# A change to a kernel

A Trainium2 kernel in raw Bass. Each change is traced through the code before it is run; then its result is given, and at the end why.

## The inputs

From the reference program:

~~~python
kernel_name = 'mk_flamingo_gated_d4_seqx_r4_c07a69'
~~~

The reference program's inputs, by name, type and shape:

~~~text
x: float32 [32, 112, 256]
ctx_1024: float32 [32, 375, 256]
mask_BxS2_bk0: bool [32, 375]
mask_BxSxS2_fk0: float32 [32, 112, 375]
mask_BxS2_bf1: bool [32, 375]
mask_BxSxS2_ik1: int32 [32, 112, 375]
g_xattn: float32 [4]
g_ffn: float32 [4]
L0_xattn_Wq: float32 [256, 256]
L0_xattn_bq: float32 [256]
L0_xattn_Wk: float32 [256, 256]
L0_xattn_bk: float32 [256]
L0_xattn_Wo: float32 [256, 256]
L0_xattn_bo: float32 [256]
L0_ffn_Wr: float32 [256, 8]
L0_ffn_norm_w: float32 [8, 256]
L0_ffn_Wg: float32 [8, 256, 512]
L0_ffn_Wu: float32 [8, 256, 512]
L0_ffn_Wd: float32 [8, 512, 256]
L0_ffn_f_norm: float32 [256]
L0_ffn_fWg: float32 [256, 128]
L0_ffn_fWu: float32 [256, 128]
L0_ffn_fWd: float32 [128, 256]
L1_ffn_ew: float32 [6, 3]
L1_ffn_act_w: float32 [6]
L1_ffn_We: float32 [20, 256, 256]
L1_ffn_be: float32 [20, 256]
L1_ffn_Wq: float32 [6, 256, 256]
L1_ffn_Wk: float32 [6, 256, 256]
L1_ffn_Wv: float32 [6, 256, 256]
L1_ffn_Wo: float32 [6, 256, 256]
L1_ffn_ln_g: float32 [256]
L1_ffn_ln_b: float32 [256]
L2_xattn_Wq: float32 [256, 256]
L2_xattn_bq: float32 [256]
L2_xattn_Wk: float32 [256, 256]
L2_xattn_bk: float32 [256]
L2_xattn_Wv: float32 [256, 256]
L2_xattn_bv: float32 [256]
L2_xattn_Wo: float32 [256, 256]
L2_xattn_bo: float32 [256]
L2_ffn_ternary_weight: int32 [256, 256]
L2_ffn_bias: float32 [256]
L2_ffn_act_scale: float32 []
L3_xattn_gamma: float32 [256]
L3_xattn_beta: float32 [256]
L3_ffn_router_w: float32 [8, 256]
L3_ffn_router_b: float32 [8]
L3_ffn_expert_weights: float32 [8, 256, 256]
~~~

## The kernel

This version passes the check below. Parts that the changes do not touch are left out, as marked.

~~~python
import concourse.bass as bass
from concourse import mybir
from itertools import count as counter
F32 = mybir.dt.float32
U32 = mybir.dt.uint32
I32 = mybir.dt.int32
U8 = mybir.dt.uint8
ALU = mybir.AluOpType
ACT = mybir.ActivationFunctionType
AX = mybir.AxisListType
B, S, D, L = 32, 112, 256, 375
P = 128
DC = D // P
# ... lines 14 to 23 left out
def sem(nc, name):
    return nc.alloc_semaphore(f"{name}_{next(SERIAL)}")
# ... lines 26 to 79 left out
def opening_constants(k, w, o, s, pool):
# ... lines 81 to 84 left out
    pool.memset(k.half[:, :], 0.5)
# ... lines 86 to 153 left out
def first_attention(k, m, t):
    nc = k.nc
    CT, XR, AHEAD, LAG = 4, 4, 10, 3
    with nc.cleanup_on_exit():
# ... lines 158 to 166 left out
        w.ctx_t_loaded = [sem(nc, f"ctx_t{j}_loaded") for j in range(CT)]
# ... lines 168 to 186 left out
        LOGITS, PLACES = (k.ps[0:S, ATT, 256 + i * G * E:256 + (i + 1) * G * E] for i in range(2))
# ... lines 188 to 192 left out
        ctx_loaded = [sem(nc, f"ctx{j}_loaded") for j in range(NB)]
# ... lines 194 to 199 left out
        with nc.Block() as block:
            @block.sync
            def _(sp):
                opening_loads(k, w, o, sp)
                sp.wait_ge(o.s["zeros_ready"], 1)
                for j in range(CT, B):
# ... lines 206 to 212 left out
                    if 2 * CT < j <= 2 * CT + E:
# ... lines 214 to 216 left out
                    if j == 2 * NB + E:
# ... lines 218 to 224 left out
            def _(pool):
# ... lines 226 to 250 left out
                def scatter(j):
                    g, turn = divmod(j - 20, G)
# ... lines 253 to 261 left out
                for j in range(B):
# ... lines 263 to 266 left out
                    if j == 4:
                        pool.iota(m.iota_i[:, :], pattern=[[1, E]], base=0, channel_multiplier=0).then_inc(m.s["iota_ready"], 1)
                        pool.iota(m.base_i[:, :], pattern=[[CAPACITY, E]], base=0, channel_multiplier=0).then_inc(m.s["iota_ready"], 1)
# ... lines 270 to 272 left out
                    n, turn = divmod(j - 8, HB)
# ... lines 274 to 289 left out
            def _(dve):
# ... lines 291 to 309 left out
                def mask_scores(j):
                    u, v = j % 2, j % LAG
                    dve.wait_ge(s["scores_done"], j + 1)
                    dve.wait_ge(s["masks_done"], j + 1)
                    if j >= LAG:
                        dve.wait_ge(s["probs_transposed"], j - LAG + 1)
                    dve.tensor_tensor_reduce(out=probs[:, v, :], in0=k.ps[0:S, SCORE + u, 0:L], in1=add[:, u, :], scale=1.0, scalar=BIG,
                                             op0=ALU.add, op1=ALU.min, accum_out=neg_top[:, v:v + 1]).then_inc(s["logits_done"], 1)
# ... lines 318 to 336 left out
                for j in range(B + LAG + 1):
# ... lines 338 to 352 left out
                    if j < B:
                        mask_scores(j)
# ... lines 355 to 369 left out
                    g, turn = divmod(j - 22, G)
# ... lines 371 to 384 left out
            def _(act):
# ... lines 386 to 418 left out
                def copy_xt(b):
                    act.wait_ge(t.s["transposed"], b + 1)
                    act.wait_ge(s["xn_transposed"], min(b + TOKENS + 3, B))
                    n, i = divmod(b, HB)
# ... lines 423 to 455 left out
            def _(pe):
# ... lines 457 to 484 left out
                def transpose_probs(j):
                    u = j % 2
                    pe.wait_ge(s["probs_done"], j + 1)
                    if j:
                        pe.wait_ge(s["probs_t_copied"], j)
                    for r in range(KC):
                        mm = pe.transpose(k.ps[0:KR, PT, r * S:(r + 1) * S], probs[:, j % LAG, r * KR:(r + 1) * KR], k.ident[0:S, 0:S])
                    mm.then_inc(s["probs_transposed"], 1)
# ... lines 493 to 500 left out
                def token_logits(b):
                    g, i = divmod(b, G)
                    n, at = divmod(b, HB)
# ... lines 504 to 509 left out
                    for c in range(DC):
                        mm = pe.matmul(LOGITS[:, i * E:(i + 1) * E], t.xr_t[n][:, c, at * S:(at + 1) * S], m.wr[:, c, :], start=c == 0, stop=c == DC - 1)
                    mm.then_inc(t.s["logits_done"], 1)
                def attend(j):
                    u = j % 2
                    if j < NB:
                        pe.wait_ge(k.ctx_first[j], 16)
                    else:
                        pe.wait_ge(ctx_loaded[j % NB], 16 * (j // NB))
                    pe.wait_ge(s["probs_t_copied"], j + 1)
                    if j:
                        pe.wait_ge(s["att_copied"], j)
                    for a in range(DC):
                        for r in range(KC):
                            mm = pe.matmul(k.ps[:, ATT, a * S:(a + 1) * S], k.ctx_sb[0:KR, j % NB, r, a * P:(a + 1) * P], probs_t[:, u, r, :],
                                           start=r == 0, stop=r == KC - 1)
                    mm.then_inc(s["att_done"], 1)
# ... lines 527 to 540 left out
                for j in range(B + LAG):
# ... lines 542 to 562 left out
                    if 0 <= j - 2 < B:
                        attend(j - 2)
# ... lines 565 to 611 left out
def routed_pieces(j):
    first = j * S
    out = []
    while first < (j + 1) * S:
        t, p = divmod(first, P)
# ... lines 617 to 623 left out
def routed_storage(k, r):
# ... lines 625 to 631 left out
    r.tiles_loaded = [sem(nc, f"tiles{h}_loaded") for h in range(B // NB)]
# ... lines 633 to 655 left out
def masked_storage(k, e):
# ... lines 657 to 661 left out
    e.ctx_t_loaded = [sem(nc, f"ctx_t{j}_loaded") for j in range(MASKED_CT)]
    e.mask_loaded = [sem(nc, f"mask{j}_loaded") for j in range(MASKED_MR)]
# ... lines 664 to 685 left out
def masked_attention(k, r, e):
# ... lines 687 to 691 left out
    with nc.cleanup_on_exit():
# ... lines 693 to 714 left out
        ctx_loaded = [sem(nc, f"ctx{j}_loaded") for j in range(NB)]
        with nc.Block() as block:
# ... lines 717 to 763 left out
            def _(dve):
# ... lines 765 to 770 left out
                def mask_scores(j):
                    u, v = j % 2, j % LAG
                    dve.wait_ge(s["scores_done"], j + 1)
                    dve.wait_ge(s["add_done"], j + 1)
                    if j >= 2:
                        dve.wait_ge(s["logits_done"], j - 1)
                    dve.scalar_tensor_tensor(kept[:, u, :], add[:, u, :], 0.0, k.ps[0:S, SCORE + u, 0:L], ALU.is_equal, ALU.mult).then_inc(s["kept_done"], 1)
                    dve.wait_ge(s["kept_done"], j + 1)
                    if j >= LAG:
                        dve.wait_ge(s["probs_transposed"], j - LAG + 1)
                    dve.tensor_tensor_reduce(out=probs[:, v, :], in0=kept[:, u, :], in1=add[:, u, :], scale=1.0, scalar=BIG,
                                             op0=ALU.add, op1=ALU.min, accum_out=neg_top[:, v:v + 1]).then_inc(s["logits_done"], 1)
# ... lines 783 to 809 left out
                for j in range(B + LAG + 1):
                    if j < B:
                        mask_scores(j)
# ... lines 813 to 887 left out
            def _(pe):
# ... lines 889 to 905 left out
                def transpose_probs(j):
                    u = j % 2
                    pe.wait_ge(s["probs_done"], j + 1)
                    if j >= 2:
                        pe.wait_ge(s["probs_t_copied"], j - 1)
                    for r in range(KC):
                        mm = pe.transpose(k.ps[0:KR, PT + u, r * S:(r + 1) * S], probs[:, j % LAG, r * KR:(r + 1) * KR], k.ident[0:S, 0:S])
                    mm.then_inc(s["probs_transposed"], 1)
                def attend(j):
                    u = j % 2
                    if j >= NB:
                        pe.wait_ge(ctx_loaded[j % NB], 16 * (j // NB))
                    pe.wait_ge(s["probs_t_copied"], j + 1)
                    if j >= 2:
                        pe.wait_ge(s["o_centred"], j - 1)
                    for r in range(KC):
                        mm = pe.matmul(k.ps[0:S, OUT + u, 0:D], probs_t[:, u, r, :], k.ctx_sb[0:KR, j % NB, r, :], start=r == 0, stop=r == KC - 1)
                    mm.then_inc(s["att_done"], 1)
                transpose_xn(0)
                for j in range(B + LAG):
# ... lines 926 to 936 left out
                    if 0 <= j - 2 < B:
                        attend(j - 2)
# ... lines 939 to 945 left out
NODES, HEADS, HD = 6, 8, D // 8
EDGES = 20
PAIR = 2
PS = PAIR * S
# ... lines 950 to 952 left out
def searched_edges():
    first = 0
    out = []
    for c in range(NODES):
        sources = min(c + 1, 5)
        start = c - sources
        out.append(((first + sources - 1, c), (first, start + 1), (first + sources // 2, start + sources // 2 + 1)))
        first += sources
    return out
def searched_storage(k, net):
    nc = k.nc
    net.wq, net.wqh, net.wkh, net.wv, net.wo = (sb(nc, name, [P, NODES, DC, D], F32) for name in ("wq", "wqh", "wkh", "wv", "wo"))
    net.bqh, net.bkh, net.bv, net.bo = (sb(nc, name, [P, NODES, DC], F32) for name in ("bqh", "bkh", "bv", "bo"))
    net.gamma = sb(nc, "gamma", [S, D], F32)
    net.beta = sb(nc, "beta", [S, D], F32)
    net.ew = sb(nc, "ew", [P, NODES * 3], F32)
    net.act_w = sb(nc, "act_w", [P, NODES], F32)
    net.be = sb(nc, "be", [P, EDGES, DC], F32)
    net.be_s = sb(nc, "be_s", [P, NODES, 3, DC], F32)
# ... lines 972 to 975 left out
    net.raw_loaded = [sem(nc, f"raw{c}_loaded") for c in range(NODES)]
    edges = searched_edges()
    def load_raw(sp, n):
        c, i = divmod(n, 5)
# ... lines 980 to 983 left out
E, F, F4, TOP_K, CAPACITY = 8, 512, 128, 2, 1024
# ... lines 985 to 987 left out
HB = G // GH
HS = HB * S
ROWS = E * CAPACITY
TILES = 4
UR = TILES * P
# ... lines 993 to 998 stand in the diff
    w.fwu = sb(nc, "fwu", [P, DC, F4], F32)
    w.fwd = sb(nc, "fwd", [P, D], F32)
    w.f_norm = sb(nc, "f_norm", [P, DC], F32)
    w.wr = sb(nc, "wr", [P, DC, E], F32)
    w.norm = sb(nc, "norm", [P, E, DC], F32)
    w.iota_i = sb(nc, "iota_i", [S, E], I32)
    w.base_i = sb(nc, "base_i", [S, E], I32)
    w.iota = sb(nc, "iota", [S, E], F32)
    w.base = sb(nc, "base", [S, E], F32)
    w.counts = sb(nc, "counts", [S, E], F32)
# ... lines 1009 to 1011 left out
    w.rstd = sb(nc, "rstd", [S, B], F32)
    w.r_inv = sb(nc, "r_inv", [S, B], F32)
    w.xr_scale = sb(nc, "xr_scale", [S, B], F32)
    w.fetch_at = sb(nc, "fetch_at", [S, TOP_K, B], U32)
    w.coef = sb(nc, "coef", [S, TOP_K, B], F32)
# ... lines 1017 to 1022 stand in the diff
def expert_slot(k, w):
    w.wg.append(sb(k.nc, "wg", [P, DC, F], F32))
    w.wu.append(sb(k.nc, "wu", [P, DC, F], F32))
    w.wd.append(sb(k.nc, "wd", [P, FC, D], F32))
def token_half_scales(k, w, pool, n):
# ... lines 1028 to 1032 left out
def token_sizes(k, w, pool, g):
    cut = slice(g * G, (g + 1) * G)
    pool.wait_ge(w.s["vars_scaled"], GH * (g + 1))
    pool.tensor_tensor(w.r_inv[:, cut], w.var_eps[:, cut], k.half[0:S, 0:G], ALU.pow).then_inc(w.s["sizes_done"], 1)
# ... lines 1037 to 1045 left out
def routing_storage(k, w, net):
# ... lines 1047 to 1049 left out
    t.xr = [home[0:S].rearrange("p n c d -> p (n c) d")[:, 0:G, :] for home in homes]
    spare = net.wo[:, :, :, :].rearrange("p n c d -> p (n c d)")
    rests = [home[:, :, :, :].rearrange("p n c d -> p (n c d)")[:, G * D:G * D + DC * HS] for home in homes]
# ... lines 1053 to 1065 left out
    t.logits = piece(G, E)
    t.top = piece(G)
    t.exps = piece(G, E)
    t.total = piece(G)
    t.probs = piece(G, E)
# ... lines 1071 to 1073 left out
    t.route = piece(TOP_K, G, E)
    t.routes = piece(G, E)
    t.group_count = piece(E)
    t.place = piece(G, E)
    t.late = piece(G, E)
    t.picked = piece(2, TOP_K, G, E)
# ... lines 1080 to 1087 left out
    assert taken[0] <= NODES * DC * D
# ... lines 1089 to 1099 left out
def token_norm(k, w, t, dve, x):
    g, j = divmod(x, G)
    dve.wait_ge(w.s["xr_scales_done"], x // HB + 1)
    dve.tensor_scalar(t.xr[g][:, j, :], k.x_sb[:, x, :], w.mean_var[:, x, 0:1], w.xr_scale[:, x:x + 1], ALU.subtract, ALU.mult).then_inc(t.s["normed"], 1)
def token_shift(k, w, t, dve, g, at):
# ... lines 1105 to 1107 left out
    dve.tensor_tensor(t.logits, at.rearrange("p (g e) -> p g e", g=G), each(w.r_inv[:, cut], E), ALU.mult).then_inc(t.s["logits_taken"], 1)
    dve.wait_ge(t.s["logits_taken"], g + 1)
    linked(t, dve, dve.tensor_reduce(t.top, t.logits, AX.X, ALU.max))
    dve.tensor_tensor(t.logits, t.logits, each(t.top, E), ALU.subtract).then_inc(t.s["logits_read"], 1)
# ... lines 1112 to 1114 left out
def token_pick(k, w, t, dve, g):
# ... lines 1116 to 1118 left out
    linked(t, dve, dve.tensor_tensor(t.probs, t.exps, each(t.total, E), ALU.mult))
# ... lines 1120 to 1126 left out
    for r in range(TOP_K):
        ins = dve.tensor_tensor(t.route[:, r, :, :], w.iota[:, :].unsqueeze(1).broadcast_to([S, G, E]), each(t.best_f[:, :, r], E), ALU.is_equal)
# ... lines 1129 to 1132 left out
def token_places(k, w, t, pe, g, at):
# ... lines 1134 to 1137 left out
    pe.matmul(at.rearrange("p (g e) -> p g e", g=G), k.ones[0:S, 0:S], w.counts[:, :].unsqueeze(1).broadcast_to([S, G, E]), start=False, stop=False)
    for j in range(G - 1):
        mm = pe.matmul(at[:, (j + 1) * E:G * E].rearrange("p (g e) -> p g e", e=E), k.ones[0:S, 0:S],
                       t.routes[:, j, :].unsqueeze(1).broadcast_to([S, G - 1 - j, E]), start=False, stop=j == G - 2)
    mm.then_inc(t.s["places_done"], 1)
def token_rows(k, w, t, dve, g, at):
# ... lines 1144 to 1146 left out
    ins = dve.scalar_tensor_tensor(t.place, place_ps, float(CAPACITY - 1), w.base[:, :].unsqueeze(1).broadcast_to([S, G, E]), ALU.min, ALU.add)
# ... lines 1148 to 1156 left out
def token_scatter(k, t, pool, g, n):
    j, r = divmod(n, TOP_K)
# ... lines 1159 to 1177 left out
def token_self(k, t, dve, x):
    g, j = divmod(x, G)
    at = k.x_sb[:, x, :]
    dve.scalar_tensor_tensor(at, t.xr[g][:, j, :], t.self_gain[:, j:j + 1], at, ALU.mult, ALU.add).then_inc(t.s["self_added"], 1)
def shared_storage(k, q, pad, free):
# ... lines 1183 to 1188 left out
    q.LOGITS = k.ps[0:S, q.LOGITS_BANK, 0:G * E]
    names = "last_transposed last_copied gate_done gated_done up_done hidden_done down_done added"
    q.s = {n: sem(nc, n) for n in names.split()}
LAST = B // G - 1
# ... lines 1193 to 1205 left out
def shared_vectors(k, w, t, q, dve, PLACES):
    s = q.s
    def hide(n):
        g, h = divmod(n, GH)
# ... lines 1210 to 1213 left out
        if g >= 2:
            dve.wait_ge(s["down_done"], HB // 2 * (n - 3))
        dve.tensor_tensor(q.hidden[:, g % 2, h, :], q.gated[:, h, :], k.ps[:, q.UP, 0:HS], ALU.mult).then_inc(s["hidden_done"], 1)
    def add_shared(n):
        g, h = divmod(n, GH)
        for j in range(h * HB, (h + 1) * HB):
            x = k.x_sb[:, g * G + j, :]
            pair, u = divmod(g * G + j, 2)
            if u == 0:
                dve.wait_ge(s["down_done"], pair + 1)
# ... lines 1224 to 1255 left out
def shared_scalars(k, t, q, act):
    s = q.s
    def copy(n):
        h, c = divmod(n, DC)
# ... lines 1260 to 1275 left out
def shared_products(k, w, t, q, pe, PLACES):
    s = q.s
    xr_t = t.xr_t + [q.last_t[:, h, :, :] for h in range(GH)]
    def transpose(n):
        h, c = divmod(n, DC)
# ... lines 1281 to 1291 left out
    def route_rows(h):
# ... lines 1293 to 1295 left out
        for i in range(HB):
            j = h * HB + i
            for c in range(DC):
                mm = pe.matmul(q.LOGITS[:, j * E:(j + 1) * E], q.last_t[:, h, c, i * S:(i + 1) * S], w.wr[:, c, :], start=c == 0, stop=c == DC - 1)
# ... lines 1300 to 1307 left out
        for bank, weights, read, done in ((q.GATE, w.fwg, "gated_done", "gate_done"), (q.UP, w.fwu, "hidden_done", "up_done")):
# ... lines 1309 to 1313 left out
    def down(n):
        g, h = divmod(n, GH)
# ... lines 1316 to 1318 left out
        for p in range(HB // 2):
# ... lines 1320 to 1325 left out
            mm.then_inc(s["down_done"], 1)
# ... lines 1327 to 1347 left out
def run_experts(k, w, net):
    nc = k.nc
    UNITS_E = CAPACITY // UR
    N = E * UNITS_E
    with nc.cleanup_on_exit():
# ... lines 1353 to 1357 left out
        rows_in = [sem(nc, f"rows{u}_in") for u in range(N)]
        rows_out = [sem(nc, f"rows{u}_out") for u in range(N)]
        names = "transposed rows_copied gate_done gated_done up_done hidden_done down_done out_copied"
        s = {n: sem(nc, n) for n in names.split()}
        RT, GATE, UP, DOWN = 0, 2, 4, 6
        with nc.Block() as block:
            @block.sync
            def _(sp):
                for u in range(N + 2):
                    if u < N:
# ... lines 1368 to 1370 left out
                    if u == 1:
                        for e in range(1, EXPERT_RING):
                            load_expert(k, w, sp, e)
                    if u >= 2:
                        sp.wait_ge(s["out_copied"], 2 * (u - 1))
                        sp.dma_start(k.outputs[(u - 2) * UR:(u - 1) * UR, :].rearrange("(p t) d -> p t d", p=P), out[:, u % 2, :, :]).then_inc(rows_out[u - 2], 16)
                    e, last = divmod(u - 1 - UNITS_E, UNITS_E)
# ... lines 1378 to 1383 stand in the diff
                for u in range(N):
                    sp.wait_ge(rows_out[u], 16)
            @block.gpsimd
            def _(pool):
                for t, name in ((net.ew[:, :], "L1_ffn_ew"), (net.act_w[:, :], "L1_ffn_act_w")):
# ... lines 1389 to 1393 left out
                for c, edges in enumerate(searched_edges()):
# ... lines 1395 to 1399 left out
                for c in range(NODES):
# ... lines 1401 to 1403 left out
                pool.wait_ge(net.s["ends_scaled"], 2 * NODES)
                pool.wait_ge(net.s["rows_scaled"], 2)
                pool.wait_ge(net.s["be_scaled"], 3 * NODES)
            @block.scalar
            def _(act):
                def copy_rows(u):
                    if u == 0:
                        act.wait_ge(w.s["norms_loaded"], 16 * E)
# ... lines 1412 to 1414 left out
                    for c in range(DC):
                        ins = act.activation(rows_t[:, u % 2, c, :], k.ps[:, RT + c, :], ACT.Copy, scale=w.norm[:, u // UNITS_E, c:c + 1])
                    ins.then_inc(s["rows_copied"], 1)
                copy_rows(0)
                for n in range(N * FC):
# ... lines 1420 to 1423 left out
                    if n % FC == 2 and n // FC + 1 < N:
                        copy_rows(n // FC + 1)
            @block.vector
            def _(dve):
                def copy_out(u):
                    if u >= 2:
                        dve.wait_ge(rows_out[u - 2], 16)
                    for b in range(2):
                        dve.wait_ge(s["down_done"], 2 * u + b + 1)
                        dve.tensor_copy(out[:, u % 2, 2 * b:2 * b + 2, :], k.ps[:, DOWN + b, :].rearrange("p (t d) -> p t d", t=2)).then_inc(s["out_copied"], 1)
                for n in range(N * FC):
                    u, f = divmod(n, FC)
                    dve.wait_ge(s["gated_done"], n + 1)
                    dve.wait_ge(s["up_done"], n + 1)
                    if u >= 2 and f == 0:
                        dve.wait_ge(s["down_done"], 2 * (u - 1))
# ... lines 1440 to 1442 left out
                copy_out(N - 1)
            @block.tensor
            def _(pe):
# ... lines 1446 to 1453 left out
                def down(u):
                    for t in range(TILES):
                        if t % 2 == 0 and u:
                            pe.wait_ge(s["out_copied"], 2 * (u - 1) + t // 2 + 1)
                        for f in range(FC):
                            if t == 0:
                                pe.wait_ge(s["hidden_done"], u * FC + f + 1)
                            mm = pe.matmul(k.ps[:, DOWN + t // 2, t % 2 * D:(t % 2 + 1) * D], hidden[:, u % 2, f, t * P:(t + 1) * P],
                                           w.wd[u // UNITS_E % EXPERT_RING][:, f, :], start=f == 0, stop=f == FC - 1)
                        if t % 2:
                            mm.then_inc(s["down_done"], 1)
                transpose(0)
                for n in range(N * FC):
                    u, f = divmod(n, FC)
                    e = u // UNITS_E
# ... lines 1469 to 1473 left out
                    for c in range(DC):
                        mm = pe.matmul(k.ps[:, GATE + n % 2, :], w.wg[e % EXPERT_RING][:, c, f * P:(f + 1) * P], rows_t[:, u % 2, c, :], start=c == 0, stop=c == DC - 1)
# ... lines 1476 to 1478 left out
                    for c in range(DC):
                        mm = pe.matmul(k.ps[:, UP + n % 2, :], w.wu[e % EXPERT_RING][:, c, f * P:(f + 1) * P], rows_t[:, u % 2, c, :], start=c == 0, stop=c == DC - 1)
# ... lines 1481 to 1483 left out
                    if f == 1 and u + 1 < N:
                        transpose(u + 1)
                down(N - 1)
def gathered_attention(k, w, net):
    nc = k.nc
    SCALE = D ** -0.5
# ... lines 1490 to 1496 stand in the diff
    with nc.cleanup_on_exit():
        mask_in = sb(nc, "mask_in", [S, MR, 2, L], F32)
        ctx_t = sb(nc, "ctx_t", [P, CT, DC, L], F32)
        fetched = sb(nc, "fetched", [S, FR, TOP_K, D], F32)
        minus_one = sb(nc, "minus_one", [S, 1], F32)
# ... lines 1502 to 1516 left out
        edge_t = sb(nc, "edge_t", [P, EDGE_RING, DC, D], F32)
        XNT, SCORE, PT, OUT, PRODUCT, BIAS = 0, 1, 3, 4, 6, 7
        OUT_BIAS = PRODUCTS * DC
        def product_bank(q):
            return OUT if q < FIRST and q % 2 else PRODUCT
# ... lines 1522 to 1525 left out
        fetch_loaded = [sem(nc, f"fetch{j}_loaded") for j in range(FR)]
        edge_loaded = [sem(nc, f"edge{j}_loaded") for j in range(EDGE_RING)]
        ctx_loaded = [sem(nc, f"ctx{j}_loaded") for j in range(NB)]
        ctx_t_loaded = [sem(nc, f"ctx_t{j}_loaded") for j in range(CT)]
        mask_loaded = [sem(nc, f"mask{j}_loaded") for j in range(MR)]
        with nc.Block() as block:
            @block.sync
            def _(sp):
# ... lines 1534 to 1537 left out
                def load_ctx_t(j):
                    if j >= CT:
                        sp.wait_ge(s["scores_done"], j - CT + 1)
                    sp.dma_start(ctx_t[:, j % CT, :, :], k.ctx_t_dram[j]).then_inc(ctx_t_loaded[j % CT], 16)
                def load_ctx(j):
                    sp.wait_ge(s["att_done"], j - NB + 1)
# ... lines 1544 to 1554 stand in the diff
                    if j % 2 == 0:
                        load_masks(j // 2)
                    load_ctx_t(j)
                    if j >= NB:
                        load_ctx(j)
                for j in range(NB):
# ... lines 1561 to 1586 left out
            def _(dve):
# ... lines 1588 to 1605 left out
                def mask_scores(j):
                    u, v = j % 2, j % LAG
                    dve.wait_ge(s["scores_done"], j + 1)
                    dve.wait_ge(s["keep_done"], j + 1)
                    if j >= 2:
                        dve.wait_ge(s["logits_done"], j - 1)
                    dve.scalar_tensor_tensor(kept[:, u, :], k.ps[0:S, SCORE + u, 0:L], -1.0, keep[:, u, :], ALU.add, ALU.mult).then_inc(s["kept_done"], 1)
                    dve.wait_ge(s["kept_done"], j + 1)
                    dve.wait_ge(s["add_done"], j + 1)
                    if j >= LAG:
                        dve.wait_ge(s["probs_transposed"], j - LAG + 1)
                    dve.tensor_tensor_reduce(out=probs[:, v, :], in0=kept[:, u, :], in1=add[:, u, :], scale=1.0, scalar=BIG,
                                             op0=ALU.add, op1=ALU.min, accum_out=neg_top[:, v:v + 1]).then_inc(s["logits_done"], 1)
# ... lines 1619 to 1634 left out
                def copy_biases():
                    dve.wait_ge(s["products_done"], PRODUCTS)
# ... lines 1637 to 1639 left out
                def add_out_biases():
                    dve.wait_ge(s["out_biases_done"], 1)
                    dve.tensor_tensor(net.bo[:, :, :], k.ps[:, BIAS, OUT_BIAS:OUT_BIAS + NODES * DC].rearrange("p (c a) -> p c a", a=DC), net.be_s[:, :, 0, :],
# ... lines 1643 to 1652 left out
                for j in range(B + LAG + 1):
                    if j < B:
                        mask_scores(j)
# ... lines 1656 to 1671 left out
            def _(act):
# ... lines 1673 to 1703 left out
                def copy_product(q):
                    c, i = divmod(q, 3)
                    act.wait_ge(s["products_done"], q + 1)
                    act.activation((net.wqh, net.wkh, net.wv)[i][:, c, :, :], k.ps[:, product_bank(q), :].rearrange("p (a d) -> p a d", a=DC), ACT.Copy,
# ... lines 1708 to 1711 left out
                for q in range(FIRST):
                    copy_product(q)
                copy_xn(0)
                for j in range(B + LAG):
# ... lines 1716 to 1724 left out
                    if j < HALVES and j % DC == DC - 1:
                        copy_product(j // DC + FIRST)
                act.wait_ge(s["products_copied"], PRODUCTS)
            @block.tensor
            def _(pe):
# ... lines 1730 to 1745 left out
                def transpose_probs(j):
                    pe.wait_ge(s["probs_done"], j + 1)
                    if j >= 1:
                        pe.wait_ge(s["probs_t_copied"], j)
                    for r in range(KC):
                        mm = pe.transpose(k.ps[0:KR, PT, r * S:(r + 1) * S], probs[:, j % LAG, r * KR:(r + 1) * KR], k.ident[0:S, 0:S])
                    mm.then_inc(s["probs_transposed"], 1)
                def attend(j):
                    u = j % 2
                    if j >= NB:
                        pe.wait_ge(ctx_loaded[j % NB], 16 * (j // NB))
                    pe.wait_ge(s["probs_t_copied"], j + 1)
                    if j == 0:
                        pe.wait_ge(s["products_copied"], FIRST)
                    if j >= 2:
                        pe.wait_ge(s["residual_done"], j - 1)
                    for r in range(KC):
                        mm = pe.matmul(k.ps[0:S, OUT + u, 0:D], probs_t[:, u, r, :], k.ctx_sb[0:KR, j % NB, r, :], start=r == 0, stop=r == KC - 1)
                    mm.then_inc(s["att_done"], 1)
                def multiply_half(q, a):
                    c, i = divmod(q, 3)
# ... lines 1767 to 1777 stand in the diff
                        mm = pe.matmul(k.ps[:, BIAS, at:at + 1], raw[:, c, m, a * P:(a + 1) * P], net.be_s[:, c, i, m:m + 1],
                                       start=m == 0, stop=m == DC - 1)
                    if a == DC - 1:
                        mm.then_inc(s["products_done"], 1)
                def multiply_out_biases():
                    pe.wait_ge(s["biases_copied"], 3)
                    for c in range(NODES):
# ... lines 1785 to 1789 left out
                for q in range(FIRST):
# ... lines 1791 to 1793 left out
                for j in range(B + LAG):
# ... lines 1795 to 1800 left out
                    if 0 <= j - 2 < B:
                        attend(j - 2)
                    if j < HALVES:
                        multiply_half(j // DC + FIRST, j % DC)
                    if j == HALVES + 4:
                        multiply_out_biases()
# ... lines 1807 to 1812 stand in the diff
        for _ in range(1, EXPERT_RING):
            expert_slot(k, w)
        run_experts(k, w, net)
H2, HD2 = 16, D // 16
VW = 32
UNIT = 4
UNITS = H2 // UNIT
QSCALE = HD2 ** -0.5
PARITIES = 2
def many_headed_storage(k, m):
# ... lines 1823 to 1832 left out
    m.ctx_t_loaded = [sem(nc, f"ctx_t{j}_loaded") for j in range(2)]
def searched_network(k, w, m):
    nc = k.nc
    edges = searched_edges()
    with nc.cleanup_on_exit():
# ... lines 1838 to 1847 left out
        nodes = sb(nc, "nodes", [P, NODES, DC, NB * S], F32)
        last = sb(nc, "last", [P, 2, DC, PS], F32)
# ... lines 1850 to 1859 left out
        ROUND_ITEMS = NODES * STREAMS
# ... lines 1861 to 1863 left out
        def place(m):
            r, i = divmod(m, ROUND_ITEMS)
# ... lines 1866 to 1870 left out
        def output_slot(c, st, g):
            return last[:, g % 2, :, :] if c == NODES - 1 else node_slot(c + 1, st)
# ... lines 1873 to 1884 left out
        with nc.Block() as block:
# ... lines 1886 to 2097 left out
            def _(pe):
# ... lines 2099 to 2109 left out
                def transpose_final(g):
                    pe.wait_ge(s["node_done"], last_item(g) + 1)
                    for b in range(PAIR):
                        for a in range(DC):
                            mm = pe.transpose(k.ps[0:S, ODD, b * D + a * P:b * D + (a + 1) * P], last[:, g % 2, a, b * S:(b + 1) * S], k.ident[:, :])
# ... lines 2115 to 2146 left out
                def transpose_probs(m, b):
                    pe.wait_ge(s["probs_normed"], m + 1)
                    if m or b:
                        pe.wait_ge(s["probs_t_copied"], PAIR * m + b)
                    for h in range(HEADS):
                        mm = pe.transpose(k.ps[0:S, PT + h // 4, h % 4 * S:(h % 4 + 1) * S],
                                          probs[:, m % 2, h % 4, b * HQ + h // 4, :], k.ident[0:S, 0:S])
                    mm.then_inc(s["probs_transposed"], 1)
# ... lines 2155 to 2183 left out
                def attend(m):
                    pe.wait_ge(s["qh_copied"], min(m + 3, ITEMS))
                    if m:
                        pe.wait_ge(s["att_copied"], m)
                        pe.wait_ge(s["node_done"], m)
                    for b in range(PAIR):
                        pe.wait_ge(s["probs_t_copied"], PAIR * m + b + 1)
                        for h in range(HEADS):
                            rows = slice(h % 4 * HD, (h % 4 + 1) * HD)
                            at = h // 4 * PS + b * S
                            mm = pe.matmul(k.ps[rows, EVEN, at:at + S], v[:, m % 3, b, h * HD:(h + 1) * HD], probs_t[:, b, h, :],
                                           start=True, stop=True)
                    mm.then_inc(s["att_done"], 1)
                for g in range(STREAMS):
                    transpose_input(g)
                for t in range(SLOTS):
# ... lines 2200 to 2217 left out
                    if 0 <= t - 2 < ITEMS:
                        attend(t - 2)
# ... lines 2220 to 2257 left out
def many_headed_attention(k, w, f):
    nc = k.nc
    with nc.cleanup_on_exit():
# ... lines 2261 to 2273 left out
        probs = sb(nc, "probs", [S, 3, UNIT, L], F32)
        neg_top = sb(nc, "neg_top", [S, 3, UNIT], F32)
        probs_t = sb(nc, "probs_t", [KR, 2, UNIT, KC, S], F32)
# ... lines 2277 to 2280 left out
        SCORE, PT, ATT, SMALL = 0, 4, 6, 7
        N = B * UNITS
        FIRST, LAST = -UNITS, N + UNITS + 1
        names = ("stats_done mean_done eps_added rstd_done normed bias_added mask_copied masks_done xn_transposed xn_t_copied q_done q_masked "
                 "gbo_done gbo_added gbo_ready v_wiped v_ready k_done k_copied v01_done v01_copied v2_done v2_copied scores_done logits_done probs_done head_transposed even_copied odd_copied "
                 " att_done raw_copied raw_transposed inv_done att_normed att_transposed att_t_copied out_done residual_done")
        s = {n: sem(nc, n) for n in names.split()}
        with nc.Block() as block:
# ... lines 2289 to 2331 left out
            def _(dve):
# ... lines 2333 to 2337 left out
                    dve.bn_aggr(mean_var[:, j % 2, :], stats[:, j % 2, :]).then_inc(s["mean_done"], 1)
                def mask_q(j):
                    dve.wait_ge(s["q_done"], j + 1)
                    if j == 0:
                        dve.wait_ge(w.s["scale_ready"], 1)
                    for a in range(DC):
# ... lines 2344 to 2356 stand in the diff
                    dve.wait_ge(s["head_transposed"], UNIT * n + h + 1)
                    if n >= 2:
                        dve.wait_ge(s["att_done"], n - 1)
                    dve.tensor_copy(probs_t[:, n % 2, h, :, :].rearrange("p r t -> p (r t)"), k.ps[0:KR, PT, 0:KC * S]).then_inc(s["even_copied"], 1)
                def norm_att(j):
                    raw = k.ps[0:S, SMALL, :].rearrange("p (h e) -> p h e", h=H2)
                    dve.wait_ge(s["raw_transposed"], j + 1)
                    dve.reciprocal(inv_sum[:, :], raw[:, :, HD2]).then_inc(s["inv_done"], 1)
# ... lines 2365 to 2367 left out
                    half = H2 // DC
                    for a in range(DC):
                        heads = slice(a * half, (a + 1) * half)
                        ins = dve.tensor_tensor(att[:, a * P:(a + 1) * P].rearrange("p (h r e) -> p r h e", h=UNIT, r=2),
                                                raw[:, heads, 0:HD2].rearrange("p (r h) e -> p r h e", r=2),
                                                inv_sum[:, heads].rearrange("p (r h) -> p r h", r=2).unsqueeze(3).broadcast_to([S, 2, UNIT, HD2]),
                                                ALU.mult)
                    ins.then_inc(s["att_normed"], 1)
# ... lines 2376 to 2389 left out
                        dve.wait_ge(w.s["rows_loaded"], 64)
                        dve.wait_ge(s["gbo_done"], 1)
                        dve.tensor_tensor(w.gbo, k.ps[0:S, ATT, 0:D], w.gbo, ALU.add).then_inc(s["gbo_added"], 1)
                        dve.wait_ge(s["gbo_added"], 1)
                        dve.tensor_scalar(w.gbo, w.gbo, k.tg[0:S, 2:3], None, ALU.mult).then_inc(s["gbo_ready"], 1)
# ... lines 2395 to 2411 stand in the diff
                        dve.wait_ge(s["residual_done"], j - 2)
                        ternary_statistics(k, f, dve, j - 3)
                    if u == 1 and j == 6:
                        dve.wait_ge(f.s["rows_loaded"], 48)
                        dve.tensor_scalar(f.scale[:, :], f.scale[:, :], 1e-5, None, ALU.max).then_inc(f.s["scale_cut"], 1)
# ... lines 2417 to 2420 left out
            def _(act):
                def exp(n, half):
                    u = n % 3
                    for h in range(2 * half, 2 * half + 2):
                        act.wait_ge(s["logits_done"], UNIT * n + h + 1)
                        act.activation(probs[:, u, h, :], probs[:, u, h, :], ACT.Exp, bias=neg_top[:, u, h:h + 1], scale=-1.0).then_inc(s["probs_done"], 1)
                def copy_odd(n, h):
                    act.wait_ge(s["head_transposed"], UNIT * n + h + 1)
                    if n >= 2:
                        act.wait_ge(s["att_done"], n - 1)
                    act.activation(probs_t[:, n % 2, h, :, :].rearrange("p r t -> p (r t)"), k.ps[0:KR, PT + 1, 0:KC * S], ACT.Copy).then_inc(s["odd_copied"], 1)
# ... lines 2432 to 2437 left out
                def copy_v01(j):
                    act.wait_ge(s["v01_done"], j + 1)
                    if j < 2:
                        act.wait_ge(s["v_ready"], j + 1)
                    if j >= 2:
                        act.wait_ge(s["att_done"], (j - 1) * UNITS)
                    act.activation(w.v[:, j % 2, 0:2, :, 0:HD2], k.ps[0:KR, SMALL, :].rearrange("p (r h e) -> p r h e", r=2, h=H2), ACT.Copy).then_inc(s["v01_copied"], 1)
# ... lines 2445 to 2449 left out
                def copy_raw(j):
                    act.wait_ge(s["att_done"], (j + 1) * UNITS)
                    act.activation(att_raw[:, :, :], k.ps[:, ATT, 0:UNITS * S].rearrange("p (u t) -> p u t", u=UNITS), ACT.Copy).then_inc(s["raw_copied"], 1)
                def copy_att_t(j):
                    act.wait_ge(s["att_transposed"], j + 1)
                    act.activation(att_t[:, :, :], k.ps[:, SMALL, 0:DC * S].rearrange("p (a t) -> p a t", a=DC), ACT.Copy).then_inc(s["att_t_copied"], 1)
                for n in range(FIRST, LAST):
                    j, u = divmod(n, UNITS)
                    if 0 <= n - 1 < N:
# ... lines 2459 to 2482 stand in the diff
                    j, u = divmod(n, UNITS)
                    a, parity = divmod(u, PARITIES)
                    pe.wait_ge(s["q_masked"], j + 1)
                    pe.wait_ge(s["k_copied"], DC * (j + 1))
                    if n:
                        pe.wait_ge(s["logits_done"], UNIT * n)
                    for h in range(UNIT):
# ... lines 2490 to 2492 left out
                def attend(n):
                    j, u = divmod(n, UNITS)
                    a, parity = divmod(u, PARITIES)
                    pe.wait_ge(s["v01_copied"], j + 1)
                    pe.wait_ge(s["v2_copied"], j + 1)
                    pe.wait_ge(s["even_copied"], 2 * n + 2)
                    pe.wait_ge(s["odd_copied"], 2 * n + 2)
                    if n == 0:
                        pe.wait_ge(s["gbo_ready"], 1)
                    if u == 0 and j:
                        pe.wait_ge(s["raw_copied"], j)
                    for r in range(KC):
                        for h in range(UNIT):
                            mm = pe.matmul(k.ps[h * VW:(h + 1) * VW, ATT, u * S:(u + 1) * S], w.v[:, j % 2, r, 8 * a + 2 * h + parity, :],
                                           probs_t[:, n % 2, h, r, :], start=r == 0, stop=r == KC - 1)
                    mm.then_inc(s["att_done"], 1)
                def transpose_probs(n, half):
                    for h in range(2 * half, 2 * half + 2):
                        pe.wait_ge(s["probs_done"], UNIT * n + h + 1)
                        if 2 * n + half:
                            pe.wait_ge(s["odd_copied" if h % 2 else "even_copied"], 2 * n + half)
                        for r in range(KC):
                            mm = pe.transpose(k.ps[0:KR, PT + h % 2, r * S:(r + 1) * S], probs[:, n % 3, h, r * KR:(r + 1) * KR], k.ident[0:S, 0:S])
                        mm.then_inc(s["head_transposed"], 1)
                def project_out(j):
                    pe.wait_ge(s["att_t_copied"], j + 1)
                    if j + 2 < B:
                        pe.wait_ge(s["v01_copied"], j + 3)
# ... lines 2521 to 2523 left out
                def project_v2(j):
                    pe.wait_ge(s["v01_copied"], j + 1)
# ... lines 2526 to 2552 left out
                def transpose_raw(j):
                    pe.wait_ge(s["raw_copied"], j + 1)
                    pe.wait_ge(s["k_copied"], DC * min(j + 3, B))
                    pe.wait_ge(s["v2_copied"], min(j + 2, B))
                    if j >= 1:
                        pe.wait_ge(s["residual_done"], j)
                    for u in range(UNITS):
                        mm = pe.transpose(k.ps[0:S, SMALL, u * P:(u + 1) * P], att_raw[:, u, :], k.ident[:, :])
# ... lines 2561 to 2573 stand in the diff
                                           start=c == 0, stop=c == DC - 1)
                    mm.then_inc(s["v01_done"], 1)
                pe.wait_ge(w.s["weights_loaded"], 64)
                pe.wait_ge(w.s["bv_spread"], 1)
                for c in range(DC):
                    mm = pe.matmul(k.ps[0:S, ATT, 0:D], w.bv_wide[:, c, :], w.wo_t[:, c, :], start=c == 0, stop=c == DC - 1)
                mm.then_inc(s["gbo_done"], 1)
                for n in range(FIRST, LAST):
# ... lines 2582 to 2599 stand in the diff
                        transpose_xn(j + 1)
                    if u == 1 and j + 1 < B:
# ... lines 2602 to 2611 stand in the diff
    nc = k.nc
    PAIRS = B // 2
    AHEAD = 6
    XT, OUT, OUTS = 0, 2, 4
    with nc.cleanup_on_exit():
        names = ("normed clipped rounded transposed copied masked guarded out_done residual_done")
        s = {n: sem(nc, n) for n in names.split()}
        ctx_loaded = [sem(nc, f"ctx{j}_loaded") for j in range(NB)]
# ... lines 2620 to 2730 left out
def routed_layer(k, r):
    nc = k.nc
    with nc.cleanup_on_exit():
# ... lines 2734 to 2754 left out
        with nc.Block() as block:
# ... lines 2756 to 2887 left out
            def _(pe):
# ... lines 2889 to 2891 left out
                def experts(j):
                    for e in range(0, E3, TWO):
                        for u in range(2):
                            at = (j // 2 * (E3 // TWO) + e // TWO) * 2 + u
                            if at >= YB:
                                before = at - YB
                                pair, w = divmod(before, E3)
# ... lines 2899 to 2918 left out
def build(nc, k):
    k.nc = nc
    with nc.cleanup_on_exit(), nc.allow_non_contiguous_dma(reason="bias vectors as columns"):
# ... lines 2922 to 2927 left out
        k.half = sb(nc, "half", [P, 16], F32)
# ... lines 2929 to 2935 left out
        k.x_loaded = [sem(nc, f"x{j}_loaded") for j in range(NB)]
# ... lines 2937 to 2941 left out
        k.ps = nc.alloc_psum_tensor("ps", [P, 8, 512], F32)
# ... lines 2943 to 3004 left out
def kernel(**inputs):
# ... lines 3006 to 3026 left out
    k.we_t_dram = nc.dram_tensor("in_L1_ffn_We_T_dram", we_t.shape, F32, kind="ExternalInput").ap()
# ... lines 3028 to 3031 left out
~~~

## The check

Each version is built for the chip and then run in the instruction-level simulator with its race detector on. The run must end, and the outputs must be finite and agree with the reference within bounds. A version can fail by a data race, a semaphore race, a deadlock, NaN or inf, wrong values, a read of memory that it has not written, or a refusal by the build. The simulator fills memory that was never written with NaN and refuses most reads of bytes that still belong to an earlier tile.

## Change 1, to the kernel above

~~~diff
--- before.py
+++ after.py
@@ -993,6 +993,7 @@
 RMS_EPS = 1e-6
 DROPPED = 65536.0
 EXPERT_RING = 3
+EARLY_EDGES = 6
 def mixture_weights(k, w):
     nc = k.nc
     w.fwg = sb(nc, "fwg", [P, DC, F4], F32)
@@ -1017,6 +1018,7 @@
     w.wg, w.wu, w.wd = [], [], []
     expert_slot(k, w)
     w.expert_loaded = [sem(nc, f"expert{e}_loaded") for e in range(E)]
+    w.early_loaded = [sem(nc, f"early{q}_loaded") for q in range(EARLY_EDGES)]
     names = ("shared_loaded norms_loaded iota_ready gate_scaled up_scaled stats_done mean_done vars_scaled xr_scales_done sizes_done vars_shifted "
              "token_rstd_done r_invs_done")
     w.s = {n: sem(nc, n) for n in names.split()}
@@ -1378,6 +1380,11 @@
                     if last == 0 and 0 <= e < E - EXPERT_RING:
                         sp.wait_ge(s["down_done"], 2 * UNITS_E * (e + 1))
                         load_expert(k, w, sp, e + EXPERT_RING)
+                    if last == 0 and e == E - EXPERT_RING:
+                        sp.wait_ge(s["down_done"], 2 * UNITS_E * (e + 1))
+                        for q in range(EARLY_EDGES):
+                            c, i = divmod(q, 3)
+                            sp.dma_start(early_edge(w, q), k.we_t_dram[searched_edges()[c][i][0]]).then_inc(w.early_loaded[q], 16)
                     for n in range(2 * (u - 2), min(2 * (u - 1), 5 * NODES)):
                         if u >= 2:
                             net.load_raw(sp, n)
@@ -1490,7 +1497,7 @@
     STEEP = 1e7
     CT, MR, LAG, XR, FR = 4, 3, 3, 4, 5
     START, SCALE_LAG = 6, 2
-    EDGE_RING, FIRST, PRODUCTS = 6, 6, 3 * NODES
+    EDGE_RING, FIRST, PRODUCTS = 6, EARLY_EDGES, 3 * NODES
     HALVES = DC * (PRODUCTS - FIRST)
     edges = searched_edges()
     mask_dram = k.inputs["mask_BxSxS2_fk0"]
@@ -1544,11 +1551,9 @@
                     sp.dma_start(k.ctx_sb[:, j % NB, :, :], k.inputs["ctx_1024"][j % B]).then_inc(ctx_loaded[j % NB], 16)
                 def load_edge(q):
                     c, i = divmod(q, 3)
-                    if q >= EDGE_RING:
+                    if q >= FIRST + EDGE_RING:
                         sp.wait_ge(s["products_done"], q - EDGE_RING + 1)
                     sp.dma_start(edge_t[:, q % EDGE_RING, :, :], k.we_t_dram[edges[c][i][0]]).then_inc(edge_loaded[q % EDGE_RING], 16)
-                for q in range(FIRST):
-                    load_edge(q)
                 for j in range(B):
                     if CT <= j < CT + PRODUCTS - FIRST:
                         load_edge(j - CT + FIRST)
@@ -1767,11 +1772,15 @@
                     raw = (net.wqh, net.wkh, net.wv)[i]
                     if a == 0:
                         pe.wait_ge(net.raw_loaded[c], 80)
-                        pe.wait_ge(edge_loaded[q % EDGE_RING], 16 * (q // EDGE_RING + 1))
+                        if q < FIRST:
+                            pe.wait_ge(w.early_loaded[q], 16)
+                        else:
+                            pe.wait_ge(edge_loaded[q % EDGE_RING], 16 * ((q - FIRST) // EDGE_RING + 1))
                         if q >= 2:
                             pe.wait_ge(s["products_copied"], q - 1 if q <= FIRST else q)
+                    edge = early_edge(w, q) if q < FIRST else edge_t[:, q % EDGE_RING, :, :]
                     for m in range(DC):
-                        pe.matmul(k.ps[:, product_bank(q), a * D:(a + 1) * D], edge_t[:, q % EDGE_RING, m, a * P:(a + 1) * P], raw[:, c, m, :],
+                        pe.matmul(k.ps[:, product_bank(q), a * D:(a + 1) * D], edge[:, m, a * P:(a + 1) * P], raw[:, c, m, :],
                                   start=m == 0, stop=m == DC - 1)
                     at = q * DC + a
                     for m in range(DC):
@@ -1807,6 +1816,10 @@
 def load_expert(k, w, sp, e):
     for t, name in ((w.wg, "L0_ffn_Wg"), (w.wu, "L0_ffn_Wu"), (w.wd, "L0_ffn_Wd")):
         sp.dma_start(t[e % EXPERT_RING][:, :, :], k.inputs[name][e]).then_inc(w.expert_loaded[e], 16)
+def early_edge(w, q):
+    slot = (E - EXPERT_RING) % EXPERT_RING
+    home = (w.wg, w.wu, w.wd)[q // 2][slot][:, :, :].rearrange("p c f -> p (c f)")
+    return home[:, q % 2 * DC * D:(q % 2 + 1) * DC * D].rearrange("p (c d) -> p c d", c=DC)
 def mixture_of_experts(k, w, net):
     nc = k.nc
     with nc.cleanup_on_exit():
@@ -2344,13 +2357,13 @@
                         ins = dve.scalar_tensor_tensor(q_t[:, j % 2, a, :, :], k.ps[:, SMALL, a * S:(a + 1) * S].unsqueeze(1).broadcast_to([P, PARITIES, S]),
                                                        w.bq[:, a:a + 1], w.q_scale.unsqueeze(2).broadcast_to([P, PARITIES, S]), ALU.add, ALU.mult)
                     ins.then_inc(s["q_masked"], 1)
-                def mask_scores(n):
+                def mask_scores(n, half):
                     j, u = n // UNITS, n % 3
                     dve.wait_ge(s["scores_done"], n + 1)
                     dve.wait_ge(s["masks_done"], j + 1)
                     if n >= 3:
                         dve.wait_ge(s["head_transposed"], UNIT * (n - 2))
-                    for h in range(UNIT):
+                    for h in range(2 * half, 2 * half + 2):
                         dve.tensor_tensor_reduce(out=probs[:, u, h, :], in0=k.ps[0:S, SCORE + h, 0:L], in1=add[:, j % 2, :], scale=1.0, scalar=BIG,
                                                  op0=ALU.add, op1=ALU.min, accum_out=neg_top[:, u, h:h + 1]).then_inc(s["logits_done"], 1)
                 def copy_even(n, h):
@@ -2395,17 +2408,19 @@
                 for n in range(FIRST, LAST):
                     j, u = divmod(n, UNITS)
                     if 0 <= n < N:
-                        mask_scores(n)
+                        mask_scores(n, 0)
+                    if 0 <= n - 2 < N:
+                        copy_even(n - 2, 0)
+                    if 0 <= n < N:
+                        mask_scores(n, 1)
                     if u == 0 and 0 <= j - 2 < B:
                         residual(j - 2)
                     if 0 <= n - 2 < N:
-                        copy_even(n - 2, 0)
+                        copy_even(n - 2, 2)
                     if u == 1 and j + 1 < B:
                         mask_q(j + 1)
                     if u == 2 and 0 <= j - 1 < B:
                         norm_att(j - 1)
-                    if 0 <= n - 2 < N:
-                        copy_even(n - 2, 2)
                     if u == 3 and j + 3 < B:
                         statistics(j + 3)
                     if u == 3 and 0 <= j - 3 < EARLY:
@@ -2459,24 +2474,24 @@
                         exp(n - 1, 1)
                     if 0 <= n < N:
                         exp(n, 0)
+                    if 0 <= n - 2 < N:
+                        copy_odd(n - 2, 1)
+                    if u == 2 and 0 <= j - 1 < B:
+                        copy_raw(j - 1)
                     if u == 1 and j + 1 < B:
                         copy_k(j + 1, 0)
                     if u == 2 and j + 1 < B:
                         copy_k(j + 1, 1)
-                    if u == 2 and 0 <= j - 1 < B:
-                        copy_raw(j - 1)
-                    if u == 3 and 0 <= j - 1 < B:
-                        copy_att_t(j - 1)
+                    if u == 3 and j + 1 < B:
+                        copy_v01(j + 1)
                     if 0 <= n - 2 < N:
-                        copy_odd(n - 2, 1)
+                        copy_odd(n - 2, 3)
                     if u == 0 and 0 <= j < B:
                         copy_v2(j)
                     if u == 0 and j + 1 < B:
                         copy_xn(j + 1)
-                    if u == 3 and j + 1 < B:
-                        copy_v01(j + 1)
-                    if 0 <= n - 2 < N:
-                        copy_odd(n - 2, 3)
+                    if u == 3 and 0 <= j - 1 < B:
+                        copy_att_t(j - 1)
             @block.tensor
             def _(pe):
                 def scores(n):
@@ -2561,13 +2576,14 @@
                     mm.then_inc(s["raw_transposed"], 1)
                 def transpose_att(j):
                     pe.wait_ge(s["att_normed"], j + 1)
+                    pe.wait_ge(s["v01_copied"], min(j + 3, B))
                     for a in range(DC):
                         mm = pe.transpose(k.ps[:, SMALL, a * S:(a + 1) * S], att[:, a * P:(a + 1) * P], k.ident[0:S, 0:S])
                     mm.then_inc(s["att_transposed"], 1)
                 def project_v01(j):
                     pe.wait_ge(s["k_copied"], DC * (j + 1))
                     if j >= 2:
-                        pe.wait_ge(s["att_t_copied"], j - 1)
+                        pe.wait_ge(s["att_normed"], j - 1)
                     for r in range(2):
                         for c in range(DC):
                             mm = pe.matmul(k.ps[0:KR, SMALL, r * D:(r + 1) * D], w.ctx_t[j % 2][:, c, r * KR:(r + 1) * KR], w.wv_t[:, c, :],
@@ -2582,18 +2598,20 @@
                     j, u = divmod(n, UNITS)
                     if 0 <= n < N:
                         scores(n)
+                    if 0 <= n - 3 < N:
+                        attend(n - 3)
+                    if 0 <= n - 2 < N:
+                        transpose_probs(n - 2, 0)
                     if u == 0 and 0 <= j - 2 < B:
                         project_out(j - 2)
                     if u == 1 and j + 1 < B:
                         project_k(j + 1, 0)
                     if u == 2 and j + 1 < B:
                         project_k(j + 1, 1)
-                    if u == 3 and 0 <= j - 1 < B:
-                        transpose_att(j - 1)
-                    if 0 <= n - 3 < N:
-                        attend(n - 3)
+                    if u == 3 and j + 1 < B:
+                        project_v01(j + 1)
                     if 0 <= n - 2 < N:
-                        transpose_probs(n - 2, 0)
+                        transpose_probs(n - 2, 1)
                     if u == 0 and 0 <= j < B:
                         project_v2(j)
                     if u == 0 and j + 1 < B:
@@ -2602,10 +2620,8 @@
                         project_q(j + 1)
                     if u == 2 and 0 <= j - 1 < B:
                         transpose_raw(j - 1)
-                    if u == 3 and j + 1 < B:
-                        project_v01(j + 1)
-                    if 0 <= n - 2 < N:
-                        transpose_probs(n - 2, 1)
+                    if u == 3 and 0 <= j - 1 < B:
+                        transpose_att(j - 1)
 MAX_INT = 127.0
 ROUND = 1.5 * 2.0 ** 23
 def ternary_layer(k, f, e, r):
~~~

### Trace

1. Hunks in order.
 - `EARLY_EDGES = 6` and six semaphores `early{q}_loaded` are added.
 - `run_experts`, sync queue: a branch at `e == E - EXPERT_RING` waits on `down_done`, then starts six DMAs into `early_edge(w, q)`.
 - `gathered_attention`: `FIRST` takes its value from `EARLY_EDGES`. `load_edge` waits only from q = 12, and the initial loop of six loads goes.
 - `multiply_half`: edges 0 to 5 come from `early_edge`, the rest from `edge_t` with new counts.
 - `early_edge` is new: views of `w.wg`, `w.wu`, `w.wd` in one ring slot.
 - Many-headed DVE: `mask_scores` is split in halves and the `copy_even` calls move.
 - Many-headed ACT: `copy_odd`, `copy_raw`, `copy_v01`, `copy_att_t` move.
 - Many-headed PE: `transpose_att` and `project_v01` swap places with new waits (bank SMALL = 7). `attend` and `transpose_probs` move.

2. Trigger count in `run_experts`. `UNITS_E` = 1024 / 512 = 2 and N = 16. `divmod(u - 3, 2)` gives e = 5, last = 0 at u = 13, inside `range(N + 2)`. The wait is `down_done` >= 2*2*6 = 24. Each unit adds two, so 24 means units 0 to 11, experts 0 to 5. The slot is (8-3) % 3 = 2, held by experts 2 and 5 only; expert 6 takes slot 0 and expert 7 slot 1. Matmuls complete in program order, so the gate and up reads of expert 5 are over as well. At u = 13 the queue has already waited for `out_copied` >= 24, and `copy_out(11)` itself waited for `down_done` 24, so no new block arises. Overwriting expert 5 closes here.

3. View shapes. `wg` is [128, 2, 512] and `wd` is [128, 4, 256], each 1024 floats per partition. `q % 2 * DC * D` gives 0 or 512, width 512, reshaped to [128, 2, 256], the shape of one `edge_t` entry. q // 2 reaches 2. Bounds close.

4. Edge counts in the new ring. q = 6 uses slot 0 and waits 16*((6-6)//6+1) = 16; q = 12 waits 32; q = 17 uses slot 5 and waits 32. The load of q = 12 waits `products_done` >= 7, so product 6, which held slot 0, is done. The loads of q = 6 to 11 find fresh slots. Closed.

5. Does the memory behind slot 2 survive until `gathered_attention` reads it? Slot 0 is made in `mixture_weights` by `expert_slot(k, w)`. Slots 1 and 2 are made here:
 `def mixture_of_experts(k, w, net):`
 `with nc.cleanup_on_exit():`
 `for _ in range(1, EXPERT_RING):` / `expert_slot(k, w)`
 `run_experts(k, w, net)`
The function ends there; the next line is the constant `H2, HD2 = 16, D // 16`. `gathered_attention` is a separate function, called neither in that body nor at the printed tail of `run_experts`. It must therefore run after the scope that owns slots 1 and 2 has closed. The Python handles stay in `w.wg[2]`, but the bytes go back to the allocator. The call site and the body of `sb` are left out; the scope itself is printed.

6. What takes those bytes? Slots 1 and 2 are 3*4096 = 12288 bytes each, 24576 in all, and they are the first allocations in their scope. `gathered_attention` opens its own scope with `mask_in` (3*2*375*4 = 9000 bytes), `ctx_t` (4*2*375*4 = 12000), `fetched` (5*2*256*4 = 10240), and later `edge_t` (12288). If the new scope starts at the same free address, slot 2 covers offsets 12288 to 24576, `ctx_t` covers 9000 to 21000 and `fetched` 21000 to 31240. Slot 2's `wg` and `wu` then lie in `ctx_t`, and most of its `wd` in `fetched`. Alignment shifts this little.

7. Is any order placed between the two users? `load_ctx_t(j)` waits only `if j >= CT`, so the first four loads carry no wait on `early_loaded` or on a product. The only wait on `early_loaded` is PE's `pe.wait_ge(w.early_loaded[q], 16)`. The end of `run_experts` waits for `rows_out`, not for `early_loaded`. The Trainium skill's DMA page states that two DMAs are not ordered by sharing an engine or queue, and only the full completion count shows that the data landed. The early edge DMA and the `ctx_t` DMA can write the same bytes. PE's read of `edge[:, m, ...]` is unordered with the `ctx_t` load. The PE wait orders the read after the early DMA only.

8. Many-headed DVE. At trip n: `mask_scores(n, 0)`, `copy_even(n-2, 0)`, `mask_scores(n, 1)`. The copy needs `head_transposed` 4(n-2)+1, from `transpose_probs(n-2, 0)`. On PE that follows only `scores(n)` and `attend(n-3)`, whose even and odd copies belong to trip n-1. `scores(n+1)` needs `logits_done` 4(n+1), reached in trip n. `exp(n, 0)` needs 4n+2, available after the first half. No cycle. `probs[:, n % 3]` is still guarded by `head_transposed` 4(n-2).

9. SMALL at trip (j, 3). `transpose_raw(j-1)` wrote it at (j, 2). `project_v01(j+1)` waits `att_normed` >= j, which is `norm_att(j-1)`, the last reader. `transpose_att(j-1)` waits `v01_copied` >= min(j+2, B), which is `copy_v01(j+1)`. At (j+1, 0) `project_out(j-1)` waits `att_t_copied` >= j before PE goes on. For j = 1: `att_normed` 1, `v01_copied` 3, then `att_t_copied` 1. For j = B = 32: no `project_v01`, the wait is `v01_copied` 32, and `project_out(31)` comes at n = 132, the last trip. The ACT order `copy_v01`, `copy_odd(n-2, 3)`, `copy_att_t` matches PE's order. Closed.

10. `copy_raw(j-1)` at (j, 2) needs `att_done` 4j, from `attend(4j-1)`, now ahead of the transposes in the same trip. `attend(4j)` at (j, 3) needs `raw_copied` j. `transpose_raw(j-1)` closes the second trip after `copy_raw` and `copy_k`. No cycle in the printed lines; the waits inside `project_k` and `project_q` are left out, and their relative order is kept.

11. Weighing. The attention reorder closes everywhere visible. The early edges sit in a slot whose scope ends before they are used, and the next scope allocates far more than 24576 bytes over that region. Unordered DMA writes, and a PE read beside a DMA write, would each come before any comparison of values. A complaint about another tile's bytes is the second candidate, wrong values the third. The one escape is an allocator that does not reuse the freed region, against the purpose of the scope. The forecast is a data race.

Verdict before the run: it fails with a data race (chance of passing: 17 in 100).

### Result

The version read memory that it had not written, or went out of bounds.

~~~text
RuntimeError: Attempt to read data for sbuf tensor wg_229 (id: 89) accessed memory that's potentially conflicting with
  - ctx_t_278 (line 27, 
~~~

## Trying a fix

Steps 5 and 6 found it: `wg_229` against `ctx_t_278` is slot 2's freed gate array under the new `ctx_t`; the message is cut after `line 27`. The repair needs a home outliving `mixture_of_experts`: slot 0, from `mixture_weights`, freed by expert 6. Enlarging that outer storage costs space.

~~~diff
--- before.py
+++ after.py
@@ -1381,5 +1381,5 @@
                         sp.wait_ge(s["down_done"], 2 * UNITS_E * (e + 1))
                         load_expert(k, w, sp, e + EXPERT_RING)
-                    if last == 0 and e == E - EXPERT_RING:
+                    if last == 0 and e == E - 2:
                         sp.wait_ge(s["down_done"], 2 * UNITS_E * (e + 1))
                         for q in range(EARLY_EDGES):
@@ -1818,5 +1818,5 @@
         sp.dma_start(t[e % EXPERT_RING][:, :, :], k.inputs[name][e]).then_inc(w.expert_loaded[e], 16)
 def early_edge(w, q):
-    slot = (E - EXPERT_RING) % EXPERT_RING
+    slot = (E - 2) % EXPERT_RING
     home = (w.wg, w.wu, w.wd)[q // 2][slot][:, :, :].rearrange("p c f -> p (c f)")
     return home[:, q % 2 * DC * D:(q % 2 + 1) * DC * D].rearrange("p (c d) -> p c d", c=DC)
~~~

The slot becomes 6 % 3 = 0. Its branch runs at u = 15 and waits `down_done` >= 28, after both units of expert 6; no later expert uses slot 0. No allocation is added. The open risk is a left-out use of slot 0 in `gathered_attention`, or a shorter life than `mixture_weights` suggests. The many-headed reorder follows and has likely not run yet; its printed waits close. Chance of passing: 77 in 100.

The patched version passed the check.

The pass confirms that slot 0 outlives `mixture_of_experts` and is free after `down_done` 28. That lifetime, and the absence of another use of slot 0, rested on left-out lines. The patch cures the fault. It gives up part of the head start, as the loads start at u = 15 instead of 13. Neither hunk was tested alone, and the patched version was not run on a chip.

## Why change 1 failed

Most reads of a tile's bytes through its handle are refused once another tile holds them; the message reports such a read. Before the change every edge lay in `edge_t`, allocated in the scope of `gathered_attention` that also reads it. A chip would likely be harmed: the `ctx_t` load can overwrite the edges, and nothing printed orders that load after their last read.

The trace in hindsight. Steps 5 and 6 reached the cause. The miss is in step 11, which ranked "Unordered DMA writes, and a PE read beside a DMA write" ahead of the stale read. The check "refuses most reads of bytes that still belong to an earlier tile", and the lifetime fault follows from the scopes once the allocator reuses the freed bytes; the refusal can come once a later tile is loaded into them before the read. Here a read through a dead handle, of bytes that a later tile can already have been loaded into, should have been ranked first, as an ownership fault.

Step 6's offsets assume the same start address; the message bears out the `wg` and `ctx_t` overlap but not the numbers. The unordered PE read and `ctx_t` load of step 7 are gone in the patched version, whose edges lie in slot 0. Steps 8 to 10 cover code that the patch left alone, and the patched version passed.

To carry over. When a change parks data in an existing buffer for a later phase, find which `cleanup_on_exit` scope allocated that very ring slot and whether it is still open at the last read. If it is not, and a later tile can be loaded into those bytes before that read, the ownership refusal is a likely outcome, beside a race.
